# A change to a kernel

A Trainium2 kernel in raw Bass. Each change is traced through the code before it is run; then its result is given, and at the end why.

## The inputs

The reference program's inputs, by name, type and shape:

~~~text
x: float32 [12500, 64]
src: int32 [200000]
dst: int32 [200000]
edge_attr_64: float32 [200000, 64]
edge_attr_8: float32 [200000, 8]
L0_gnn_eps: float32 [1]
L0_gnn_W1: float32 [64, 128]
L0_gnn_b1: float32 [128]
L0_gnn_gamma1: float32 [128]
L0_gnn_beta1: float32 [128]
L0_gnn_W2: float32 [128, 64]
L0_gnn_b2: float32 [64]
L0_gnn_gamma2: float32 [64]
L0_gnn_beta2: float32 [64]
L1_gnn_W1: float32 [136, 64]
L1_gnn_b1: float32 [64]
L1_gnn_W2: float32 [64, 64]
L1_gnn_b2: float32 [64]
L2_gnn_W_self1: float32 [64, 64]
L2_gnn_W_neigh1: float32 [64, 64]
L2_gnn_b1: float32 [64]
L2_gnn_W_self2: float32 [64, 64]
L2_gnn_W_neigh2: float32 [64, 64]
L2_gnn_b2: float32 [64]
L3_gnn_W: float32 [64, 64]
L3_gnn_b: float32 [64]
~~~

## The kernel

This version passes the check below. Parts that the changes do not touch are left out, as marked.

~~~python
from contextlib import ExitStack
import numpy as np
import concourse.bass as bass
import concourse.mybir as mybir
F32 = mybir.dt.float32
BF16 = mybir.dt.bfloat16
FP8 = mybir.dt.float8e4
I16 = mybir.dt.int16
I32 = mybir.dt.int32
ALU = mybir.AluOpType
ACT = mybir.ActivationFunctionType
AX = mybir.AxisListType
P = 128
NODES, EDGES, D = 12500, 200000, 64
WINDOWS = -(-NODES // P)
TILES = 8
GROUP = P * TILES
GROUPS = -(-EDGES // GROUP)
SLOTS = 4
ROUNDS = GROUPS // SLOTS
CHUNKS = 7
# ... lines 22 to 25 left out
SCHED = 4
COUNTS = (1 << 24) - 1
EDGE_F = 8
PAIR = 2 * D
PARTS = 3
PAIR_END = WINDOWS + 2
ATTR_PIECE = EDGE_F * GROUPS * GROUP // P // ROUNDS
EPS = 1e-5
CELL_TILES = 21
# ... lines 35 to 38 left out
CAP = 32
SLOT_TILES = 25
SLOTS_OF = SLOT_TILES + 1
PAGES = 4 * SLOT_TILES
PICK = 4
BANK_TILES = 5
CELL_ROW = WINDOWS * CAP // 4
PAIR_ROW = SLOTS_OF * P
AT_PAST = 4 * CELLS + 8
SPILL_WORDS = CELLS * 3 * D // 2
# ... lines 49 to 56 left out
assert CELLS * CELL_EDGES >= EDGES and CELLS <= P and 4 * CAP == P and CELL_EDGES <= MARK
# ... lines 58 to 60 left out
def build(nc, a):
    ctx = ExitStack()
    with ctx:
        def sb(name, shape, dt=F32):
            return ctx.enter_context(nc.sbuf_tensor(name, shape, dt))
        def sem(name):
            return ctx.enter_context(nc.semaphore(name))
# ... lines 68 to 71 left out
        split_words = PAIR_END * PARTS * D // 2
        split = wide[:, 0:split_words].bitcast(BF16).rearrange("p (w i d) -> p w i d", i=PARTS, d=D)
        store = sb("store", [P, WINDOWS * D + ARENA])
        x, arena = store[:, 0:WINDOWS * D].rearrange("p (w d) -> p w d", d=D), store[:, WINDOWS * D:]
        spill = store[:, 0:SPILL_WORDS].bitcast(BF16).rearrange("p (g n) -> p g n", n=PARTS * D)
# ... lines 77 to 82 left out
        rows_b = carve(SLOTS * TILES * PARTS * D // 2).bitcast(BF16).rearrange("p (s j n) -> p s j n", s=SLOTS, j=TILES)
# ... lines 84 to 87 left out
        attr = wide[0:PARTS * PARTS * EDGE_F, split_words:split_words + SLOTS * GROUP // 2].bitcast(BF16)
# ... lines 89 to 94 left out
        value = [carve(TILES * PARTS * (D + 1) // 2).bitcast(BF16).rearrange("p (j i d) -> p j i d", j=TILES, i=PARTS)
                 for _ in range(SLOTS)]
        next_id = sb("next_id", [P, 1])
        slot_dst = wide[:, split_words:split_words + CELLS * SLOTS_OF]
# ... lines 99 to 119 left out
        w_l1p = sb("w_l1p", [EDGE_F, PARTS, D], BF16)
        w_l1s = sb("w_l1s", [PARTS * PARTS * EDGE_F, D], BF16)
        w_sq = sb("w_sq", [P, 6, D])
        col = sb("col", [P, 8])
        ps_all = ctx.enter_context(nc.psum_tensor("ps_all", [P, 4096], F32))
        ps_turn, ps_out = ps_all[:, 0:1024], ps_all[:, 1024:3072]
        ps_sum = ps_all[:, 3072:4096].rearrange("p (b n) -> p b n", b=2)
# ... lines 127 to 130 left out
        table_b = nc.dram_tensor("table_b", (P * WINDOWS, PARTS * D), BF16, kind="Internal").ap()
        x_d = nc.dram_tensor("x_d", (P, WINDOWS, D), F32, kind="Internal").ap()
        cells_d = nc.dram_tensor("cells_d", (CELLS, P, CELL_ROW), F32, kind="Internal").ap()
        lows_d = nc.dram_tensor("lows_d", (CELLS, WINDOWS * CAP), BF16, kind="Internal").ap()
        pairs_d = nc.dram_tensor("pairs_d", (CELLS, P, PAIR_ROW), F32, kind="Internal").ap()
        past_d = nc.dram_tensor("past_d", (2, P, CELLS * CELL_TILES), F32, kind="Internal").ap()
        attr_d = nc.dram_tensor("attr_d", (PARTS, EDGE_F, GROUPS, GROUP), BF16, kind="Internal").ap()
# ... lines 138 to 140 left out
        def hold(eng, s, value):
            eng.wait_ge(s, value)
            eng.sem_inc(s_tick, 1)
# ... lines 144 to 164 left out
        def setup():
# ... lines 166 to 202 left out
            with nc.Block() as block:
                @block.sync
                def _(sp):
                    for to, of in edge_loads:
                        sp.dma_start(to, of).then_inc(s_edges, 16)
                    for to, of in loads:
                        sp.dma_start(to, of).then_inc(s_load, 16)
# ... lines 210 to 214 left out
                    for i in range(PARTS):
                        for j in range(PARTS):
                            at = (i * PARTS + j) * EDGE_F
                            sp.dma_start(w_l1s[at:at + EDGE_F, :], w_l1p[:, j, :]).then_inc(s_w_store, 16)
                    sp.wait_ge(s_sched, 16)
                    sp.wait_ge(s_w_store, 16 * PARTS * PARTS)
                @block.scalar
                def _(act):
                    act.wait_ge(s_load, 16 * len(loads))
                    nc.scalar.copy(w_l1p[:, 0, :], w_l1e[:, :]).then_inc(s_w_act, 1)
                    act.wait_ge(s_w_dve, 1)
                    nc.scalar.copy(w_l1p[:, 1, :], w_l1e[:, :]).then_inc(s_w_act, 1)
                @block.gpsimd
                def _(pool):
# ... lines 229 to 244 left out
                    for b in range(SLOTS):
                        for i in range(PARTS):
# ... lines 247 to 287 left out
        def prepare_table(norm, parts_of, stored, keep=False):
# ... lines 289 to 300 left out
            with nc.Block() as block:
                @block.vector
                def _(dve):
# ... lines 304 to 318 left out
                    if n_parts:
                        for b, w in enumerate(both):
                            dve.wait_ge(s_act, act0 + n_sq + b + 1)
                            link(nc.vector.tensor_tensor(agg[:, w, 0:D], parts_of[:, w, :], split[:, w, 0, :],
                                                         ALU.subtract))
                        for b, w in enumerate(both):
                            dve.wait_ge(s_act, act0 + n_sq + b + 3)
                            link(nc.vector.tensor_tensor(split[:, w, 2, :], agg[:, w, 0:D], split[:, w, 1, :],
                                                         ALU.subtract))
                @block.scalar
                def _(act):
# ... lines 330 to 337 left out
                    if n_parts:
                        for b, w in enumerate(both):
                            if norm:
                                act.wait_ge(s_dve, dve0 + n_begin + 4 + 2 * (b + 1))
                            nc.scalar.copy(split[:, w, 0, :], parts_of[:, w, :]).then_inc(s_act, 1)
                        for b, w in enumerate(both):
                            act.wait_ge(s_dve, dve0 + n_norm + b + 1)
                            nc.scalar.copy(split[:, w, 1, :], agg[:, w, 0:D]).then_inc(s_act, 1)
                @block.gpsimd
                def _(pool):
                    if n_parts:
                        nc.gpsimd.memset(split[:, WINDOWS:PAIR_END, :, :], 0.0)
                @block.sync
                def _(sp):
# ... lines 352 to 354 left out
                    for b, w in enumerate(both):
                        if stored == "parts":
                            sp.wait_ge(s_dve, dve0 + n_norm + 3 + b)
                            sp.dma_start(table_b.rearrange("(p w) n -> p w n", p=P)[:, w, :],
                                         split[:, w, :, :].rearrange("p w i d -> p w (i d)")).then_inc(s_parts, 16)
# ... lines 360 to 365 left out
        def edge_pass(tag, kind):
# ... lines 367 to 374 left out
            attr_parts = onehot_t[0][:, :, :].rearrange("p j n -> p (j n)")[:, 0:PARTS * ATTR_PIECE].rearrange(
                "p (i n) -> p i n", i=PARTS)
            attr_of = a["edge_attr_8"].rearrange("f g e -> (f g e)").rearrange("(p n) -> p n", p=P)
            attr_to = attr_d.rearrange("i f g e -> i (f g e)").rearrange("i (p n) -> p i n", p=P)
            def attr_copies(act, g0, r):
                if r == 0:
                    hold(act, s_attr_out, g0 * (16 // SLOTS) + 16)
                    hold(act, s_attr_in, g0 * (16 // SLOTS) + 16)
                    nc.scalar.copy(attr_parts[:, 0, :], attr_rest).then_inc(s_attr_act, 2)
                if r == 1:
                    hold(act, s_attr_dve, g0 + 2)
                    nc.scalar.copy(attr_parts[:, 1, :], attr_rest).then_inc(s_attr_act, 2)
                if r == 3:
                    hold(act, s_attr_dve, g0 + 4)
                    at = g0 * (ATTR_PIECE // SLOTS)
                    act.dma_start(attr_to[:, :, bass.ds(at, ATTR_PIECE)], attr_parts).then_inc(s_attr_out, 16)
                    if there(g0, r, 1):
                        act.dma_start(attr_rest, attr_of[:, bass.ds(at + ATTR_PIECE, ATTR_PIECE)]).then_inc(s_attr_in, 16)
# ... lines 393 to 407 left out
            s_done = only(all_, "s_done")
# ... lines 409 to 417 left out
            def schedules(eng, g0, lo, hi):
                regs = [eng.alloc_register(f"word_{nc.next_id()}") for _ in range((hi - lo) * SCHED)]
                eng.load(regs, sched[0:1, bass.ds((g0 + lo) * SCHED, (hi - lo) * SCHED)])
                of = {}
                for k in range(lo, hi):
                    at = (k - lo) * SCHED
                    of[k] = (eng.snap(regs[at], donate=True, min_val=0, max_val=WINDOWS - 1),
                             eng.snap(regs[at + 1], donate=True, min_val=1, max_val=PAIR_END - 1),
                             eng.snap(regs[at + 2], donate=True, min_val=1 - WINDOWS, max_val=GROUPS * (WINDOWS + 1)),
                             eng.snap(regs[at + 3], donate=True, min_val=1 - WINDOWS, max_val=GROUPS * (WINDOWS + 1)))
                return of
            def over_groups(eng, body, before, words=None):
                if before:
                    of = schedules(eng, -SLOTS, SLOTS, words[1]) if words and words[1] > SLOTS else {}
                    for g in range(-before, 0):
                        body(-SLOTS, g % SLOTS, of)
                with eng.Fori(0, ROUNDS - 1) as it:
                    of = schedules(eng, it * SLOTS, *words) if words else {}
                    for r in range(SLOTS):
                        body(it * SLOTS, r, of)
                of = schedules(eng, GROUPS - SLOTS, *words) if words else {}
                for r in range(SLOTS):
                    body(GROUPS - SLOTS, r, of)
            def there(g0, r, k):
                return not isinstance(g0, int) or 0 <= g0 + r + k < GROUPS
# ... lines 443 to 447 left out
            with nc.Block() as block:
# ... lines 449 to 459 left out
                def _(sp):
                    def load(g0, r, _):
                        g = g0 + r
                        sp.wait_ge(s_side_free, g0 + r + 1)
                        if mlp:
                            sp.dma_start(side_i[:, r, :], a["dst_rows"][bass.ds(g, 1), :].to_broadcast(
                                [P, GROUP])).then_inc(s_side[r], 16)
                            for i in range(PARTS):
                                at = i * PARTS * EDGE_F
                                sp.dma_start(
                                    attr[at:at + PARTS * EDGE_F, r, :],
                                    attr_d[i:i + 1, :, bass.ds(g, 1), :].rearrange("i f o e -> i f (o e)").to_broadcast(
                                        [PARTS, EDGE_F, GROUP])).then_inc(s_side[r], 16)
# ... lines 473 to 476 left out
                side_count = 16 * (1 + PARTS) if mlp else 16
                @block.scalar
                def _(act):
# ... lines 480 to 482 left out
                    def parts(g0, r, _):
                        if features and there(g0, r, 0):
                            attr_copies(act, g0, r)
                        if there(g0, r, 2):
                            slot = (r + 2) % SLOTS
                            act.wait_ge(s_rest, g0 + (r + 3))
                            nc.scalar.copy(value[slot][:, :, 1, 0:D], rows_f[:, slot, :, :]).then_inc(s_mid, 1)
                        if there(g0, r, 3):
# ... lines 491 to 496 left out
                            else:
                                nc.scalar.copy(value[slot][:, :, 0, 0:D], v).then_inc(s_high, 1)
# ... lines 499 to 502 left out
                def _(dve):
                    for _ in range(SLOTS):
                        dve.sem_inc(s_side_free, 1)
                    for _ in range(2):
                        dve.sem_inc(s_done, 1)
# ... lines 508 to 512 left out
                    def build(k, g, w, signal, placed, count):
# ... lines 514 to 517 left out
                        for j in range(TILES):
                            last = nc.vector.tensor_scalar(onehots[:, k, j, :], lanes[:, :], place[:, j:j + 1], None,
                                                           ALU.is_equal)
                        last.then_inc(signal, 2)
                    def add_up(k, w, offset):
                        reach(dve, s_sum, offset + w + 1)
                        reach(dve, s_add, offset + w)
                        to = agg[:, bass.ds(w, 2), 0:width]
                        nc.vector.tensor_tensor(
                            to, ps_pair[k][:, 0:2 * width].rearrange("p (b d) -> p b d", b=2), to, ALU.add).then_inc(s_add, 2)
# ... lines 528 to 533 left out
                    def body(g0, r, of):
                        if there(g0, r, 1):
                            build((r + 1) % 2, g0 + (r + 1), of[r + 1][0], s_hot, s_place, g0 + (r + 2))
                        if there(g0, r, 2):
# ... lines 538 to 541 left out
                        if there(g0, r, 0):
                            low, end, offset, more = of[r]
# ... lines 544 to 548 left out
                            dve.sem_inc(s_done, 1)
                        if features and there(g0, r, 0):
                            attr_subtract(dve, g0, r)
                        if mlp and there(g0, r, 4):
                            low4, end4, offset4, _ = of[r + 4]
# ... lines 554 to 558 left out
                        if there(g0, r, 3):
# ... lines 560 to 562 left out
                            if mlp:
                                _, end3, offset3, _ = of[r + 3]
# ... lines 565 to 569 left out
                        if there(g0, r, 2):
# ... lines 571 to 575 left out
                        if there(g0, r, 3):
# ... lines 577 to 580 left out
                def _(pe):
                    def segment(g0, r, of):
                        low, end, offset, more = of[r]
                        hold(pe, s_value, g0 + (r + 1))
                        hold(pe, s_done, g0 + (r + 1))
                        hold(pe, s_hot, g0 * 2 + (2 * r + 2))
                        with pe.Fori(low, end, 2) as w:
                            reach(pe, s_hot_more, more + w)
                            for b in range(2):
                                for j in range(TILES):
                                    for i in range(PARTS):
                                        last = nc.tensor.matmul(
# ... lines 593 to 595 left out
                                last.then_inc(s_sum, 1)
                    def hidden(g0, r, of):
                        low, end, offset, _ = of[r + 4]
                        hold(pe, s_side[r], filled(g0, r, 4, side_count))
                        if there(g0, r, 2):
# ... lines 601 to 605 left out
                        with pe.Fori(low, end, 2) as w:
                            for b in range(2):
                                reach(pe, s_hot_t, offset + w + b)
                                for i in range(PARTS):
                                    for j in range(TILES):
                                        last = nc.tensor.matmul(
                                            ps_hid[:, r % 2, j * D:(j + 1) * D], onehot_t[b][:, j, :],
                                            split[:, bass.ds(w + b, 1), i, :].rearrange("p o d -> p (o d)"),
                                            start=False, stop=True, skip_group_check=True)
                                last.then_inc(s_dest, 1)
                    def body(g0, r, of):
                        if there(g0, r, 0):
                            segment(g0, r, of)
                        if mlp and there(g0, r, 4):
                            hidden(g0, r, of)
                    over_groups(pe, body, 4 if mlp else 0, (0, 8 if mlp else 4))
        def over_cells(eng, body, before=0, after=0, step=CELL_STEP):
# ... lines 623 to 632 left out
        def cells_setup():
# ... lines 634 to 653 left out
            at = [0]
            def room(n):
                at[0] += n
                return arena[:, at[0] - n:at[0]]
# ... lines 658 to 661 left out
            rank_hot = room(CELL_TILES * CAP // 2).bitcast(BF16).rearrange("p (t r) -> p t r", r=CAP)
            slots = [room(CELL_TILES * CAP * 3 // 2).bitcast(BF16).rearrange("p (t v r) -> p t v r", v=3, r=CAP)
                     for _ in range(2)]
            spot_low, spot_high, spot_int = room(CELL_TILES), room(CELL_TILES), room(CELL_TILES).bitcast(I32)
            low_hot = [room(CELL_TILES * CAP // 2).bitcast(BF16).rearrange("p (t r) -> p t r", r=CAP) for _ in range(2)]
# ... lines 667 to 669 left out
            lows = [room(CAP // 2).bitcast(BF16)[0:WINDOWS, :] for _ in range(2)]
            low_rows = [room(WINDOWS * CAP // 2).bitcast(BF16) for _ in range(2)]
            rows = [room(CELL_ROW) for _ in range(4)]
            cells_b, spots_b, both_b = (room(n).bitcast(BF16) for n in (PAGES // 2, 8, CAP // 2))
            assert at[0] <= ARENA
            ps_rank = ps_all[:, 0:2560].rearrange("p (b n) -> p b n", n=512)
            ps_sums = ps_all[:, 2560:2560 + 4 * PAGES + CELL_TILES]
            ps_low, ps_slot = ps_all[0:WINDOWS, 3072:3072 + CAP], ps_all[:, 3584:3584 + SLOT_TILES + 4]
            ps_cells, ps_spots = ps_all[0:2 * CAP, 3072 + CAP:3072 + CAP + PAGES], ps_all[0:CAP, 3328:3328 + 16]
# ... lines 679 to 683 left out
            with nc.Block() as block:
# ... lines 685 to 700 left out
                def _(dve):
# ... lines 702 to 718 left out
                    link(nc.vector.tensor_tensor(both_b[0:2 * CAP, :], same_b[0:2 * CAP, 0:CAP], same_b[0:2 * CAP, CAP:2 * CAP],
# ... lines 720 to 737 left out
            with nc.Block() as block:
                @block.vector
                def _(dve):
                    def spill_slots(it, r):
# ... lines 742 to 752 left out
                        nc.vector.tensor_scalar(spot_int, spot_int, CAP - 1, None, ALU.bitwise_and).then_inc(s_spot_int, 1)
# ... lines 754 to 760 left out
                        nc.vector.tensor_tensor(
                            low_hot[r % 2], lanes[:, 0:CAP].unsqueeze(1).to_broadcast([P, CELL_TILES, CAP]),
                            over(spot_low, CAP), ALU.is_equal)
                        hold(dve, s_spot, (g0 + r) * 4 + 3)
                        nc.vector.tensor_tensor(
                            high_hot, lanes[:, 0:P].rearrange("p (j r) -> p r j", r=CAP)[:, 0:1, :].to_broadcast(
# ... lines 767 to 772 left out
                    def body(it, r):
                        g0 = it * step
                        if within(it, r, 0, step):
# ... lines 776 to 787 left out
                            nc.vector.tensor_scalar(over_cap[r % 2], top, MARK + CAP, None, ALU.is_ge).then_inc(s_over, 1)
# ... lines 789 to 791 left out
                            nc.vector.tensor_tensor(
                                rank_hot, lanes[:, 0:CAP].unsqueeze(1).to_broadcast([P, CELL_TILES, CAP]),
                                over(rank, CAP), ALU.is_equal).then_inc(s_rank_hot, 1)
# ... lines 795 to 797 left out
                            nc.vector.tensor_tensor(
                                slots[r % 2], rank_hot.unsqueeze(2).to_broadcast([P, CELL_TILES, 3, CAP]),
                                values[:, here, 0:3].unsqueeze(3).to_broadcast([P, CELL_TILES, 3, CAP]),
# ... lines 801 to 819 left out
                def _(pe):
                    def body(it, r):
                        g0 = it * step
                        if within(it, r, 0, step):
# ... lines 824 to 826 left out
                            to = ps_sums[:, at_over:at_over + CELL_TILES]
                            last = nc.tensor.matmul(to, upper_b, now, start=True, stop=False, skip_group_check=True)
                            for t in range(CELL_TILES - 1):
                                last = nc.tensor.matmul(
                                    to[:, t + 1:], ones_b, now[:, t:t + 1].to_broadcast([P, CELL_TILES - 1 - t]),
                                    start=False, stop=True, skip_group_check=True)
                            if not within(it, r, 1, step):
                                last.then_inc(s_sums, 1)
                        if within(it, r, 1, step):
                            cells = cell_of[(r + 1) % 4]
                            hold(pe, s_cell, g0 + (r + 2))
                            for b in range(4):
                                for t in range(b * BANK_TILES, (b + 1) * BANK_TILES):
                                    last = nc.tensor.matmul(
                                        ps_sums[:, b * PAGES:(b + 1) * PAGES], same_b, cells[:, t, :],
                                        start=(t == 0 and not within(it, r, 0, step)), stop=True, skip_group_check=True)
                            last.then_inc(s_sums, 1)
# ... lines 844 to 856 left out
                            for b in range(4):
                                for lo in range((b + 1) * BANK_TILES, CELL_TILES, BANK_TILES):
                                    end = min(lo + BANK_TILES, CELL_TILES)
                                    last = nc.tensor.matmul(
# ... lines 861 to 863 left out
                            last.then_inc(s_prefix, 1)
                        if within(it, r, -2, step):
# ... lines 866 to 868 left out
                            for j in range(4):
                                nc.tensor.matmul(ps_slot[j * CAP:(j + 1) * CAP, 0:SLOT_TILES], both_b[0:2 * CAP, :],
                                                 cells_b[0:2 * CAP, :].rearrange("p (q j) -> p j q", j=4)[:, j, :],
                                                 start=True, stop=True, skip_group_check=True)
                            for j in range(4):
                                last = nc.tensor.matmul(ps_slot[j * CAP:(j + 1) * CAP, SLOT_TILES:SLOT_TILES + 4],
                                                        same_b[0:CAP, 0:CAP], spots_b[0:CAP, j * 4:(j + 1) * 4],
                                                        start=False, stop=True, skip_group_check=True)
                            last.then_inc(s_spread, 1)
                        if within(it, r, -1, step):
# ... lines 879 to 887 left out
                            for t in range(CELL_TILES):
                                last = nc.tensor.matmul(ps_spots, low_hot[k][:, t, :],
                                                        spot_of[k][:, t, :, :].rearrange("p j v -> p (j v)"),
                                                        start=False, stop=True, skip_group_check=True)
                            last.then_inc(s_mats, 1)
                    over_cells(pe, body, 1, 2, step)
                @block.scalar
                def _(act):
                    def body(it, r):
                        g0 = it * step
                        if within(it, r, 0, step) or within(it, r, 1, step):
# ... lines 899 to 905 left out
                            nc.scalar.copy(sums[(r + 1) % 2][:, lo:hi], ps_sums[:, lo:hi]).then_inc(s_summed, 1)
                        if within(it, r, -2, step):
                            hold(act, s_spread, g0 + (r - 1))
                            nc.scalar.copy(slot_dst[:, bass.ds((g0 + (r - 2)) * SLOTS_OF, SLOT_TILES)], ps_slot[:, 0:SLOT_TILES])
                            nc.scalar.copy(spilled[:, bass.ds((g0 + (r - 2)) * 4, 4)],
                                           ps_slot[:, SLOT_TILES:SLOT_TILES + 4]).then_inc(s_row, 1)
                        if within(it, r, -1, step):
# ... lines 913 to 915 left out
                            nc.scalar.copy(lows[(r - 1) % 2], ps_low).then_inc(s_lows, 1)
                            nc.scalar.copy(cells_b[0:2 * CAP, :], ps_cells)
                            nc.scalar.copy(spots_b[0:CAP, :], ps_spots).then_inc(s_taken, 1)
                    over_cells(act, body, 1, 2, step)
                @block.sync
                def _(sp):
                    sp.dma_start(past_d[1:2, :, :].rearrange("o p e -> p (o e)"), scratch_f).then_inc(s_target, 16)
                    def body(it, r):
                        g0 = it * step
                        if within(it, r, 0, step):
                            hold(sp, s_lows, g0 + (r + 1))
                            sp.dma_start(lows_d[bass.ds(g0 + r, 1), :].rearrange("o (w r) -> w (o r)", r=CAP),
# ... lines 928 to 931 left out
                            sp.dma_start(low_rows[r % 2], lows_d[bass.ds(g0 + r, 1), :].to_broadcast(
                                [P, WINDOWS * CAP])).then_inc(s_low_rows[r % 2], 16)
# ... lines 934 to 943 left out
            ps_before, ps_words = ps_all[0:n, 0:2], ps_all[0:1, 512:512 + (SCHED + 1) * P]
            with nc.Block() as block:
# ... lines 946 to 957 left out
                def _(dve):
# ... lines 959 to 970 left out
                    of = spilled.rearrange("p (g v) -> p v g", v=4)
                    link(nc.vector.tensor_tensor(slot_dst.rearrange("p (g s) -> p s g", s=SLOTS_OF)[:, SLOT_TILES, :],
                                                 of[:, 1, :], of[:, 2, :], ALU.add))
                    link(nc.vector.scalar_tensor_tensor(out=own, in0=of[:, 0, :], scalar=float(WINDOWS), in1=of[:, 3, :],
# ... lines 975 to 978 left out
                    sp.dma_start(past_d[0:1, :, :].rearrange("o p e -> p (o e)"), past).then_inc(s_shown, 16)
                    sp.wait_ge(s_shown, 16)
        cell_sems = []
        def cell_pass(start=None, bring=False, make=True):
            names = ("gathered", "evicted", "done", "place", "place_more", "hot", "hot_more", "sum", "sum_more", "add_more", "add",
                     "ones", "clear", "rest_dve", "rest_pe", "rest_own", "landed0", "landed1", "kept0", "kept1", "brought0", "brought1", "spilled", "past_in")
            if not cell_sems:
                cell_sems.extend(sem(f"s_cell_{n}") for n in names)
            (s_gathered, s_evicted, s_done, s_place, s_place_more, s_hot, s_hot_more, s_sum, s_sum_more, s_add_more, s_add,
             s_ones, s_clear, s_rest_dve, s_rest_pe, s_rest_own, *in_twos, s_spilled, s_past_in) = cell_sems
            s_cell, s_kept, s_brought = (in_twos[i:i + 2] for i in (0, 2, 4))
            s_fetched = [again(f"s_fetched{k}", 16 * len(range(k, CELLS, 4))) for k in range(4)]
            at = [SPILL_WORDS - WINDOWS * D]
            def room(n):
                at[0] += n
                return arena[:, at[0] - n:at[0]]
            gather_hot = [v.bitcast(FP8) for v in (room(CELL_ROW), turned[:, 1, 0:CELL_ROW])]
            pair_words = [room(PAIR_ROW) for _ in range(3)]
            pairs_hot = [v.bitcast(BF16).rearrange("p (q n) -> p q n", n=2 * P) for v in pair_words]
            picked = [room(SLOT_TILES * PARTS * D // 2).bitcast(BF16).rearrange("p (q n) -> p q n", n=PARTS * D)
                      for _ in range(2)]
            place = [turned[:, 1, CELL_ROW + k * SLOTS_OF:CELL_ROW + (k + 1) * SLOTS_OF] for k in range(3)]
            assert at[0] <= ARENA, at
            rest_sums = turned[:, 0, 0:P]
            sums = [rest_sums[:, k * D:(k + 1) * D] for k in range(2)]
            rest_ones, rest_diag = turned[:, 0, P:2 * P], turned[:, 0, 2 * P:3 * P]
            rest_hot = turned[:, 0, 3 * P:3 * P + P // 2].bitcast(BF16)
            rest_rows = turned[:, 0, 4 * P:4 * P + PARTS * D // 2].bitcast(BF16)
            rest_to = turned[:, 0, 5 * P:6 * P].bitcast(BF16)
            rest_place, rest_from = turned[:, 0, 6 * P:6 * P + 1], turned[:, 0, 6 * P + 1:6 * P + 2]
            ps_pick = [ps_all[:, k * 1024:k * 1024 + PICK * 256].rearrange("p (q n) -> p q n", n=256) for k in range(2)]
# ... lines 1010 to 1016 stand in the diff
                        eng.snap(regs[1], donate=donate, min_val=1, max_val=WINDOWS),
                        eng.snap(regs[2], donate=donate, min_val=1 - WINDOWS, max_val=most),
                        eng.snap(regs[3], donate=donate, min_val=1 - WINDOWS, max_val=most))
            def over_rounds(eng, body):
                rounds = CELLS // CELL_STEP
                regs = [eng.alloc_register(f"cell_word_{nc.next_id()}") for _ in range(SCHED + 1)]
                def words():
                    low, end, more, pairs = ranged(eng, regs[0:SCHED], False)
                    return low, end, more, pairs, eng.snap(regs[SCHED], min_val=0, max_val=WINDOWS - 1)
                def following(it, r):
                    def load():
                        eng.load(regs, sched[0:1, bass.ds(it * (CELL_STEP * SCHED) + (r + 1) * SCHED, SCHED + 1)])
                    return load
                eng.load(regs[SCHED:SCHED + 1], sched[0:1, 0:1])
                body(-1, CELL_STEP - 1, [None] * SCHED + [eng.snap(regs[SCHED], min_val=0, max_val=WINDOWS - 1)],
                     following(-1, CELL_STEP - 1))
                with nc.Fori(0, rounds, engines=[eng.engine], hint_back_edge=True) as it:
                    for r in range(CELL_STEP):
                        body(it, r, words(), following(it, r))
                for r in range(CELLS - rounds * CELL_STEP):
                    body(rounds, r, words(), following(rounds, r))
            def there(it, r, k):
                return within(it, r, k, CELL_STEP)
            def one_more(eng, n):
                eng.reg_add(n, n, 1)
                return n
            def segment(to, k, half, rows, spill, tiles):
                for q in tiles:
                    last = nc.tensor.matmul(to, pairs_hot[k][:, q, half * P:(half + 1) * P],
                                            rows[:, q, :] if q < SLOT_TILES else spill,
                                            start=(q == 0), stop=True, skip_group_check=True)
                return last
            def reduce_visit(of, k):
                return nc.vector.tensor_reduce(sums[k], of.rearrange("p (i d) -> p d i", i=PARTS), AX.X, ALU.add)
            def add_visit(w, k):
                to = agg[:, bass.ds(w, 1), 0:D].rearrange("p o d -> p (o d)")
                return nc.vector.tensor_tensor(to, sums[k], to, ALU.add)
            with nc.Block() as block:
                @block.gpsimd
                def _(pool):
# ... lines 1057 to 1062 left out
                    for g in range(CELLS):
                        if g >= SPILL_AHEAD:
                            pool.wait_ge(s_gathered, (g - SPILL_AHEAD) * n_pick + 1)
                        nc.gpsimd.indirect_dma_start(
                            spill[:, g, :], None, table_b,
                            bass.IndirectOffsetOnAxis(ap=spill_row[:, g:g + 1], axis=0)).then_inc(s_fetched[g % 4][0], 16)
                        if g >= 3:
                            fetched(g - 3)
                    for g in range(CELLS - 3, CELLS):
                        fetched(g)
                @block.sync
                def _(sp):
                    def body(it, r):
                        if within(it, r, -2, CELL_STEP):
                            hold(sp, s_gathered, (it * CELL_STEP + (r - 1)) * n_pick)
                        if within(it, r, 0, CELL_STEP):
                            sp.dma_start(gather_hot[r % 2].bitcast(F32), cells_d[bass.ds(it * CELL_STEP + r, 1), :, :].rearrange(
                                "o p n -> p (o n)")).then_inc(s_cell[r % 2], 16)
                        if within(it, r, -1, CELL_STEP):
                            k = (r - 1) % 2
                            kept = pairs_d[bass.ds(it * CELL_STEP + (r - 1), 1), :, :].rearrange("o p n -> p (o n)")
                            if make:
                                hold(sp, s_hot, (it * CELL_STEP + r) * 2)
                                sp.dma_start(kept, pair_words[k]).then_inc(s_kept[k], 16)
                            else:
                                if within(it, r, -3, CELL_STEP):
                                    hold(sp, s_gathered, (it * CELL_STEP + (r - 1)) * n_pick + 1)
                                sp.dma_start(pair_words[k], kept).then_inc(s_brought[k], 16)
                    over_cells(sp, body, 0, 1)
                    if make:
                        for k in range(2):
                            sp.wait_ge(s_kept[k], 16 + 16 * len(range(k, CELLS, 2)))
                @block.scalar
                def _(act):
                    for _ in range(2):
# ... lines 1098 to 1111 stand in the diff
                    for _ in range(2):
                        dve.sem_inc(s_done, 1)
                        dve.sem_inc(s_add_more, 1)
                    for k in range(2):
                        dve.sem_inc(s_kept[k], 16)
                        nc.vector.memset(picked[k][2 * CAP:P, SLOT_TILES - 1, :], 0.0).then_inc(s_clear, 1)
                    if start is None:
                        nc.vector.memset(agg[:, :, :], 0.0).then_inc(s_add, 1)
                    else:
                        nc.vector.memset(agg[:, WINDOWS:PAIR_END, :], 0.0)
                        nc.vector.tensor_copy(agg[:, 0:WINDOWS, 0:D], start[:, :, :]).then_inc(s_add, 1)
                    def build(k, g, w, placed, n_placed, signal):
                        nc.vector.tensor_scalar(place[k], slot_dst[:, bass.ds(g * SLOTS_OF, SLOTS_OF)], first[:, bass.ds(w, 1)],
                                                1.0, ALU.subtract, ALU.subtract).then_inc(placed, 2)
                        reach(dve, placed, n_placed)
                        for q in range(SLOTS_OF):
                            last = nc.vector.tensor_scalar(pairs_hot[k][:, q, :], lanes[:, :], place[k][:, q:q + 1], None,
                                                           ALU.is_equal)
                        last.then_inc(signal, 2)
                    def add_up(of, w, k, added, signal, count):
                        reach(dve, s_add, added)
                        reduce_visit(of, k).then_inc(signal, 1)
                        reach(dve, signal, count)
                        add_visit(w, k).then_inc(s_add, 1)
                    def body(it, r, words, following):
                        g0 = it * CELL_STEP
                        g = g0 + r
                        low, end, more, pairs, low1 = words
                        if there(it, r, 0):
                            with dve.If(low + 2 < end):
                                build(2, g, low + 2, s_place_more, pairs + (low + 2), s_hot_more)
                        if there(it, r, 1):
                            if make:
                                k = (r + 1) % 2
                                if within(it, r, -1, CELL_STEP):
                                    hold(dve, s_kept[k], it * 16 + (r + 1) * 16)
                                build(k, g0 + (r + 1), low1, s_place, g0 * 2 + (2 * r + 4), s_hot)
                            following()
                        if not there(it, r, 0):
                            return
                        hold(dve, s_sum, g0 + (r + 1))
                        add_up(ps_first[r % 2], low, 0, (more + low) + (g0 + (r + 1)), s_done, g0 + (r + 3))
                        with dve.If(low + 1 < end):
                            reach(dve, s_sum_more, more + (low + 1))
                            add_up(ps_extra[0], low + 1, 1, (more + low) + (g0 + (r + 1)), s_add_more, more + (low + 3))
                        with dve.If(low + 2 < end):
                            with dve.Fori(low + 2, end, 2) as w:
                                reach(dve, s_sum_more, more + w)
                                add_up(ps_extra[1], w, 0, (more + w) + g, s_add_more, more + (w + 2))
                                with dve.If(w + 1 < end):
                                    reach(dve, s_sum_more, more + (w + 1))
                                    add_up(ps_extra[0], w + 1, 1, (more + w) + (g0 + (r + 1)), s_add_more, more + (w + 3))
                                with dve.If(w + 2 < end):
                                    build(2, g, w + 2, s_place_more, pairs + (w + 2), s_hot_more)
                    over_rounds(dve, body)
# ... lines 1167 to 1191 stand in the diff
                                if c == 0:
                                    if make:
                                        hold(pe, s_hot, (g0 + (r + 1)) * 2)
                                    else:
# ... lines 1196 to 1207 stand in the diff
                        last.then_inc(s_sum, 1)
                        every = range(SLOTS_OF)
                        with pe.If(low + 1 < end):
                            reach(pe, s_add_more, more + (low + 2))
                            segment(ps_extra[0], k, 1, picked[k], rows_of, every).then_inc(s_sum_more, 1)
                        with pe.If(low + 2 < end):
                            with pe.Fori(low + 2, end, 2) as w:
                                reach(pe, s_hot_more, pairs + w)
                                reach(pe, s_add_more, more + w)
                                segment(ps_extra[1], 2, 0, picked[k], rows_of, every).then_inc(s_sum_more, 1)
                                with pe.If(w + 1 < end):
                                    reach(pe, s_add_more, more + (w + 1))
                                    segment(ps_extra[0], 2, 1, picked[k], rows_of, every).then_inc(s_sum_more, 1)
                    over_rounds(pe, body)
            def past_pass():
                past_source, past_target = (pair_words[k][:, 0:CELLS * CELL_TILES] for k in range(2))
                ps_pair = ps_all[:, 2048:2048 + 2 * PARTS * D]
                def if_any(eng):
                    some = eng.alloc_register(f"cell_past_{nc.next_id()}")
                    eng.load([some], sched[0:1, AT_PAST + CELLS:AT_PAST + CELLS + 1])
                    return eng.If(eng.snap(some, donate=True, min_val=0, max_val=P * (WINDOWS * P + 1)) > 0)
                def for_past(eng, body):
                    words = [eng.alloc_register(f"cell_past_word_{nc.next_id()}") for _ in range(SCHED + 1)]
                    with eng.Fori(0, CELLS) as g:
                        eng.load(words[:SCHED], sched[0:1, bass.ds(g * SCHED, SCHED)])
                        eng.load(words[SCHED:], sched[0:1, bass.ds(g + AT_PAST, 1)])
                        low, end, _, _ = ranged(eng, words[:SCHED])
                        with eng.If(eng.snap(words[SCHED], donate=True, min_val=0, max_val=P * (WINDOWS * P + 1)) > 0):
                            body(g, low, end)
                    eng.sem_inc(s_tick, 1)
                with nc.Block() as block:
                    @block.gpsimd
# ... lines 1240 to 1242 left out
                    def _(sp):
                        with if_any(sp):
                            for i, to in enumerate((past_source, past_target)):
                                sp.dma_start(to, past_d[i:i + 1, :, :].rearrange("o p e -> p (o e)")).then_inc(s_past_in, 16)
                    @block.vector
                    def _(dve):
# ... lines 1249 to 1258 left out
                        def past_slots(g, low, end):
                            with dve.Fori(g * CELL_TILES, (g + 1) * CELL_TILES) as e:
# ... lines 1261 to 1268 left out
                                with dve.Fori(low, end, 2) as w:
# ... lines 1270 to 1273 left out
                                    own(nc.vector.tensor_reduce(
                                        rest_sums, ps_pair.rearrange("p (b i d) -> p b d i", b=2, i=PARTS), AX.X, ALU.add))
                                    to = agg[:, bass.ds(w, 2), 0:D]
                                    own(nc.vector.tensor_tensor(to, rest_sums.rearrange("p (b d) -> p b d", b=2), to, ALU.add))
# ... lines 1278 to 1281 left out
                    def _(pe):
# ... lines 1283 to 1287 left out
                        def past_slots(g, low, end):
                            def pick(w, begin):
                                asked()
                                nc.tensor.matmul(ps_rest, rest_hot, split[:, w, :, :].rearrange("p o i d -> p (o i d)"),
                                                 start=begin, stop=True, skip_group_check=True).then_inc(s_rest_pe, 1)
                            with pe.Fori(0, CELL_TILES):
# ... lines 1294 to 1299 left out
                                with pe.Fori(low, end, 2):
                                    asked()
                                    for b in range(2):
                                        last = nc.tensor.matmul(
                                            ps_pair[:, b * PARTS * D:(b + 1) * PARTS * D], rest_to[:, b * P:(b + 1) * P],
                                            rest_rows, start=(b == 0), stop=True, skip_group_check=True)
                                    last.then_inc(s_rest_pe, 1)
# ... lines 1307 to 1322 left out
        def node_stage(weights, width, prepare, prepare_links, finish, finish_links):
# ... lines 1324 to 1328 left out
            s_done, done0 = again("s_stage_done", CHUNKS + room)
            with nc.Block() as block:
                @block.vector
                def _(dve):
                    for _ in range(room):
                        dve.sem_inc(s_done, 1)
# ... lines 1335 to 1337 left out
                    def end(c, k, count):
                        hold(dve, s_prod, c + (prod0 + 1))
                        finish(linker(dve, s_dve, count), c, part_b[k], results(width, k))
                        dve.sem_inc(s_done, 1)
# ... lines 1342 to 1351 left out
                def _(act):
                    def step(c, k):
                        act.wait_ge(s_ps, c + (ps0 + 1))
                        nc.scalar.copy(turned[:, k, :], ps_parts[k][:, 0:PAIRS * P]).then_inc(s_turned, 1)
                    in_pairs(act, step, CHUNKS)
                @block.tensor
                def _(pe):
                    def turn(c, k):
                        hold(pe, s_part, c + (part0 + 1))
                        for q in range(PAIRS):
                            last = nc.tensor.transpose(
                                ps_parts[k][:, q * P:(q + 1) * P],
                                part_a[k][:, 2 * q:2 * q + 2, :].rearrange("p w d -> p (w d)"), ident[:, :])
                        last.then_inc(s_ps, 1)
                    def multiply(c, k):
                        hold(pe, s_turned, c + (turned0 + 1))
                        hold(pe, s_done, c + (done0 + 1))
                        to = results(width, k)
                        for w in range(CW):
                            half = slice((w % 2) * D, (w % 2) * D + D)
                            last = nc.tensor.matmul(to[:, w % 2, w // 2, :],
                                                    turned[half, k, (w // 2) * P:(w // 2 + 1) * P], weights[half, :],
                                                    start=True, stop=True)
                        last.then_inc(s_prod, 1)
# ... lines 1376 to 1414 left out
        def gin_nodes():
# ... lines 1416 to 1420 left out
            with nc.Block() as block:
# ... lines 1422 to 1443 left out
                def _(pe):
                    def turn(c, k):
                        hold(pe, s_part, c + 1)
                        for q in range(PAIRS):
                            last = nc.tensor.transpose(
                                ps_parts[k][:, q * P:(q + 1) * P],
                                part_a[k][:, 2 * q:2 * q + 2, :].rearrange("p w d -> p (w d)"), ident[:, :])
                        last.then_inc(s_ps, 1)
                    def multiply(c, k):
                        hold(pe, s_turned, c + 1)
                        for b in range(2):
                            hold(pe, s_y, c * 2 + (b + 1))
                            half = slice(b * D, b * D + D)
                            for lo in range(0, n_turn, n_out):
                                hi = min(lo + n_out, n_turn)
                                last = nc.tensor.matmul(ps_half[:, b, lo:hi], w_l0a[half, :], turned[half, k, lo:hi],
                                                        start=True, stop=True)
                            last.then_inc(s_prod, 1)
# ... lines 1462 to 1468 left out
                def _(act):
                    act.sem_inc(s_y, 1)
                    act.sem_inc(s_y, 1)
                    def copy(c, k):
                        act.wait_ge(s_ps, c + 1)
                        nc.scalar.copy(turned[:, k, :], ps_parts[k][:, 0:n_turn]).then_inc(s_turned, 1)
# ... lines 1475 to 1481 left out
                    def step(c, k):
                        copy(c + 1, 1 - k)
                        take(c)
                    copy(0, 0)
# ... lines 1486 to 1521 left out
            with nc.Block() as block:
# ... lines 1523 to 1532 left out
                def _(pe):
                    def step(c, k):
                        hold(pe, s_staged, c + 1)
                        hold(pe, s_x, c + 1)
                        for w in range(CW):
                            last = nc.tensor.transpose(ps_half[:, k, w * D:(w + 1) * D],
                                                       staged[k][:, w * P:(w + 1) * P], ident[0:D, 0:D])
                        last.then_inc(s_back, 1)
# ... lines 1541 to 1554 left out
        def batch_norm(tag, rows_, at):
            s_stat, s_dve, s_act = sem(f"s_bn_stat{tag}"), sem(f"s_bn_dve{tag}"), sem(f"s_bn_act{tag}")
            y = wide[0:rows_, :]
            with nc.Block() as block:
                @block.vector
                def _(dve):
# ... lines 1561 to 1569 left out
                    link(nc.vector.tensor_tensor(bn[0:rows_, 1:2], bn[0:rows_, 0:1], col[0:rows_, at:at + 1], ALU.mult))
                    link(nc.vector.tensor_tensor(bn[0:rows_, 2:3], moments[0:rows_, 0:1], bn[0:rows_, 1:2], ALU.mult))
                    link(nc.vector.tensor_tensor(bn[0:rows_, 3:4], col[0:rows_, at + 1:at + 2], bn[0:rows_, 2:3],
# ... lines 1573 to 1696 left out
~~~

## The check

Each version is built for the chip and then run in the instruction-level simulator with its race detector on. The run must end, and the outputs must be finite and agree with the reference within bounds. A version can fail by a data race, a semaphore race, a deadlock, NaN or inf, wrong values, a read of memory that it has not written, or a refusal by the build. The simulator fills memory that was never written with NaN and refuses most reads of bytes that still belong to an earlier tile.

## Change 1, to the kernel above

~~~diff
--- before.py
+++ after.py
@@ -1010,7 +1010,9 @@
             ps_visit = [ps_all[:, 2048 + 512 * k:2048 + 512 * k + PARTS * D] for k in range(4)]
             ps_first, ps_extra = ps_visit[0:2], ps_visit[2:4]
             ps_spread, ps_rest = ps_all[:, 0:P], ps_all[:, 512:512 + PARTS * D]
-            n_pick = -(-SLOT_TILES // PICK)
+            ps_last = [ps_all[0:2 * CAP, at + PARTS * D:at + 2 * PARTS * D] for at in (2048, 2560)]
+            chunks = SLOT_TILES // PICK
+            n_pick = chunks + 1
             def ranged(eng, regs, donate=True):
                 most = CELLS * (WINDOWS + 1)
                 return (eng.snap(regs[0], donate=donate, min_val=0, max_val=WINDOWS - 1),
@@ -1098,14 +1100,14 @@
                         act.sem_inc(s_evicted, 1)
                     def body(it, r):
                         g0 = it * CELL_STEP
-                        for c in range(n_pick):
-                            hold(act, s_gathered, (g0 + r) * n_pick + (c + 1))
-                            of = ps_pick[(r + c) % 2][:, :, 0:PARTS * D]
-                            if c < n_pick - 1:
-                                nc.scalar.copy(picked[r % 2][:, c * PICK:(c + 1) * PICK, :], of).then_inc(s_evicted, 1)
-                            else:
+                        for c in range(chunks):
+                            hold(act, s_gathered, (g0 + r) * n_pick + (c + 1 + (c > 3)))
+                            nc.scalar.copy(picked[r % 2][:, c * PICK:(c + 1) * PICK, :],
+                                           ps_pick[c % 2][:, :, 0:PARTS * D]).then_inc(s_evicted, 1)
+                            if c == 3:
+                                hold(act, s_gathered, (g0 + r) * n_pick + 5)
                                 nc.scalar.copy(picked[r % 2][0:2 * CAP, SLOT_TILES - 1, :],
-                                               of[0:2 * CAP, 0, :]).then_inc(s_evicted, 1)
+                                               ps_last[r % 2]).then_inc(s_evicted, 1)
                     over_cells(act, body)
                 @block.vector
                 def _(dve):
@@ -1167,25 +1169,27 @@
                 @block.tensor
                 def _(pe):
                     pe.wait_ge(s_clear, 2)
+                    def pick_window(k, w, to):
+                        return nc.tensor.matmul(to[w % 4 * CAP:(w % 4 + 1) * CAP, :], gather_hot[k][:, w * CAP:(w + 1) * CAP],
+                                                split[:, w, :, :].rearrange("p i d -> p (i d)"), start=True, stop=True)
                     def gather(it, r, c):
                         k, g = (r + 1) % 2, it * CELL_STEP + (r + 1)
                         if c == 0:
                             hold(pe, s_cell[k], (it * (CELL_STEP // 2) + ((r + 1) // 2 + 1)) * 16)
                         hold(pe, s_evicted, g * n_pick + (c + 1))
-                        for q in range(PICK):
-                            for j in range(4):
-                                w = (c * PICK + q) * 4 + j
-                                if w < WINDOWS:
-                                    last = nc.tensor.matmul(
-                                        ps_pick[(r + 1 + c) % 2][j * CAP:(j + 1) * CAP, q, 0:PARTS * D],
-                                        gather_hot[k][:, w * CAP:(w + 1) * CAP],
-                                        split[:, w, :, :].rearrange("p i d -> p (i d)"), start=True, stop=True)
+                        for w in range(c * PICK * 4, (c + 1) * PICK * 4):
+                            last = pick_window(k, w, ps_pick[c % 2][:, w // 4 - c * PICK, 0:PARTS * D])
                         last.then_inc(s_gathered, 1)
+                        if c == 3:
+                            hold(pe, s_done, g + 1)
+                            for w in range(chunks * PICK * 4, WINDOWS):
+                                last = pick_window(k, w, ps_last[k])
+                            last.then_inc(s_gathered, 1)
                     def body(it, r, words, following):
                         g0 = it * CELL_STEP
                         k = r % 2
                         low, end, more, pairs, _ = words
-                        for c in range(n_pick):
+                        for c in range(chunks):
                             if there(it, r, 1):
                                 gather(it, r, c)
                             if there(it, r, 0):
@@ -1196,12 +1200,12 @@
                                         hold(pe, s_brought[k], it * 16 + 16)
                                     hold(pe, s_done, g0 + (r + 1))
                                     rows_of = spill[:, bass.ds(g0 + r, 1), :].rearrange("p o n -> p (o n)")
-                                if c == n_pick - 1:
+                                hold(pe, s_evicted, (g0 + r) * n_pick + (7 if c < 4 else c + 4))
+                                if c == chunks - 1:
                                     hold(pe, s_spilled, g0 + (r + 1))
-                                hold(pe, s_evicted, (g0 + r) * n_pick + (c + 3))
                                 last = segment(ps_first[k], k, 0, picked[k], rows_of,
-                                               range(c * PICK, (c + 1) * PICK if c < n_pick - 1 else SLOTS_OF))
-                            if c == n_pick - 2 and there(it, r, 1):
+                                               range(c * PICK, (c + 1) * PICK if c < chunks - 1 else SLOTS_OF))
+                            if c == chunks - 2 and there(it, r, 1):
                                 following()
                         if not there(it, r, 0):
                             return
~~~

### Trace

1. The hunks in order.
   - Hunk 1 adds `ps_last`: partitions 0:64, columns 2240:2432 and 2752:2944 of `ps_all`. It also adds `chunks = 25 // 4 = 6` and sets `n_pick = 7`.
   - Hunk 2 alters the ScalarE eviction: six chunk copies from `ps_pick[c % 2]`, and the last tile from `ps_last[r % 2]` after chunk 3. It touches `s_gathered` and `s_evicted`.
   - Hunk 3 adds `pick_window`, rewrites `gather`, adds a wait on `s_done`, and makes the body loop run over `chunks`.
   - Hunk 4 alters the `s_evicted` wait of `segment`, the final range of q and the place of `following()`.

2. Constants and banks. WINDOWS = ceil(12500/128) = 98. The old `n_pick` was ceil(25/4) = 7 and the new one is 6 + 1 = 7, so every unchanged multiple of `n_pick` keeps its value. A bank is 512 fp32. `ps_pick[0]` is banks 0-1, `ps_pick[1]` banks 2-3, `ps_first` banks 4 and 5, `ps_extra` banks 6 and 7. `ps_first[0]` takes columns 2048:2240 and `ps_last[0]` 2240:2432, disjoint inside bank 4; bank 5 is alike. So `ps_last[k]` shares a bank and quadrants 0 and 1 with `ps_first[k]`. That is the place to test.

3. Shapes. For chunk c, w runs from 16c to 16c+15 and `w // 4 - c * PICK` gives 0..3. For c=5, w ends at 95. The remainder is w = 96, 97, with `w % 4` = 0 and 1, landing on partitions 0:32 and 32:64 of `ps_last[k]`, each [32, 192]. The copy goes from [64, 192] to `picked[r % 2][0:64, 24, :]`, which matches. Rows 64:128 of tile 24 come from the `memset` with `s_clear`, and `pe.wait_ge(s_clear, 2)` stands. ScalarE may read PSUM and write SBUF.

4. Count of `s_gathered`. Per cell PE gives chunks 0..3 → 1..4, the last tile → 5, chunks 4, 5 → 6, 7. ScalarE waits for `c + 1 + (c > 3)`: 1, 2, 3, 4, then 5, then 6, 7. All match. The sync engine's `(it * CELL_STEP + (r - 1)) * n_pick` means all seven of cell g-2 before `gather_hot[r % 2]` is reloaded. The seventh is chunk 5, which PE issues last; the Trainium skill's TensorE page says that matmuls start and complete in program order, so the w = 96, 97 reads are over as well.

5. Count of `s_evicted`, which ScalarE starts at 2. After cell g's chunks 0..3 it is 7g+3..7g+6, after the last tile 7g+7, after chunks 4 and 5 7g+8 and 7g+9. Does `hold(pe, s_evicted, g * n_pick + (c + 1))` free the right buffer?
   - c=0 needs chunk 4 of cell g-1: 2+7(g-1)+6 = 7g+1, as waited.
   - c=1 needs chunk 5 of g-1: 7g+2, as waited.
   - c=2 needs chunk 0: 7g+3.
   - c=3 needs chunk 1: 7g+4.
   - c=4 needs chunk 2: 7g+5.
   - c=5 needs chunk 3: 7g+6.

   All six agree. The parity moved from `(r + 1 + c) % 2` to `c % 2` on both engines, which fits six chunks per cell.

6. The wait of `segment`: for c < 4 it is 7g+7, so chunks 0..3 and the last tile are out; c=4 gives 7g+8, c=5 gives 7g+9. Each covers the tiles it reads. At c=5 the range is 20..25: tiles 20..24 and the spill at q=25. Tile 24 was out at 7g+7, and `s_spilled` is still awaited before that chunk. `rows_of` is set at c=0. The order of q is unchanged, so `start` falls only on q=0.

7. Suspicion: does a `start=True` into `ps_last[k]` clear the bits of an open `ps_first[k]` sum? In the trip for cell G, `gather` works on cell G+1 with k = (G+1) % 2, while `segment` sums into `ps_first[G % 2]`. One is bank 4, the other bank 5. The group in the gather's bank is that of G-1, already complete. In trip G+1 the q=0 matmul clears bits in the bank holding `ps_last[k]`, but not the data, and by then the tile has been copied out (step 6). Nothing accumulates in `ps_last`. No harm arises.

8. Suspicion: a bank collision with VectorE, which reduces `ps_first[k]` of cell G-1 in the bank where PE writes `ps_last[k]` for cell g = G+1. The code holds `s_done >= g + 1`. VectorE raises `s_done` by 2 first and by 1 on each `reduce_visit` of `ps_first`, one per cell; g+1 therefore means g-1 reductions, cells 0..g-2 = 0..G-1. The increment is on the reduce itself, so its read has finished. For g = 0 and 1 the waits are 1 and 2, met by the initial two. `add_visit` reads SBUF `sums`, not PSUM.

9. Suspicion: ScalarE reads `ps_last[k]` of cell g while PE writes `ps_first[k]` of the same cell, same bank. That is the `s_evicted >= 7g+7` wait at c=0, which the old c+3 form (7g+3) would not have met; the new 7 does, and 7g+7 is exactly the last-tile copy. ScalarE is strict FIFO, so no later copy stands in for it. The next write of `ps_last[k]`, for cell g+2, comes after those segments on PE. VectorE reads `ps_first[k]` of cell g only after `s_sum`. The bank has one user at a time.

10. Suspicion: deadlock through the new `s_done` wait. In trip G PE waits at c=3 for VectorE's reduction of G-1. That needs `s_sum` of G-1, incremented in trip G-1, and VectorE's earlier build of cell G, which needs `s_kept` of G-2 from the sync engine. The sync engine's body for G-1 needs `s_gathered` 7(G-2) and `s_hot` of G-2, all past. ScalarE meanwhile waits for 5 only after chunk 3, and PE's chunks 4 and 5 need 7g+5 and 7g+6, which chunks 2 and 3 supply. In the preliminary trip, cell 0 needs `s_done >= 1`. No cycle. The last cell has no gather and runs only segments.

11. Reuse of `picked[r % 2]`: ScalarE writes after `s_gathered` 7g+1, from trip g-1, after every matmul of trip g-2, extra visits included. `following()` at c=4 still precedes the extras; the words use `ranged(eng, ..., False)` snaps, without donation, and these were already used after the reload. The `s_spilled` wait still follows all seven gathers of G+1, so its supply from the Pool queue is unaltered.

12. Weighing. Counts, banks and operand shapes all agree, and the lines left out between the hunks decide none of them. The riskiest access is the write of `ps_last[k]` beside `ps_first[k]` in one bank; `hold(pe, s_done, g + 1)` orders it behind VectorE, and the 7 in the `s_evicted` wait orders ScalarE's read before the next sum. The forecast is a pass.

Verdict before the run: it passes the check (chance of passing: 90 in 100).

### Result

The version passed the check. It also gave the right result on a Trainium2 chip.

## Why change 1 passed

A near version failed with a data race:

~~~text
PsumBankConflict: PSUM bank conflict (core 0): DVE READ(ps_all) and the earlier Activation READ(ps_all) both use PSUM bank 7, partitions 0-31, and nothing orders them: the earlier instruction is Activation instruction #1941 and engine DVE is only synchronized with Activation instructions through #1938.
Prior Instruction I-21987 : ACT TensorCopy out=[dt.bfloat16@store_set+40544:[[45544, 64], [1, 192]]] in=[dt.float32@ps_all_set+3776:[[4096, 64], [1, 192]]]  update:S[s_cell_evicted]++1
[cut]
~~~

From that version to this one:

~~~diff
--- before.py
+++ after.py
@@ -1011,5 +1011,5 @@
             ps_first, ps_extra = ps_visit[0:2], ps_visit[2:4]
             ps_spread, ps_rest = ps_all[:, 0:P], ps_all[:, 512:512 + PARTS * D]
-            ps_last = ps_all[0:2 * CAP, 3584 + PARTS * D:3584 + 2 * PARTS * D]
+            ps_last = [ps_all[0:2 * CAP, at + PARTS * D:at + 2 * PARTS * D] for at in (2048, 2560)]
             chunks = SLOT_TILES // PICK
             n_pick = chunks + 1
@@ -1102,10 +1102,11 @@
                         g0 = it * CELL_STEP
                         for c in range(chunks):
-                            hold(act, s_gathered, (g0 + r) * n_pick + (c + 1 + (c > 0)))
+                            hold(act, s_gathered, (g0 + r) * n_pick + (c + 1 + (c > 3)))
                             nc.scalar.copy(picked[r % 2][:, c * PICK:(c + 1) * PICK, :],
                                            ps_pick[c % 2][:, :, 0:PARTS * D]).then_inc(s_evicted, 1)
-                            if c == 0:
-                                hold(act, s_gathered, (g0 + r) * n_pick + 2)
-                                nc.scalar.copy(picked[r % 2][0:2 * CAP, SLOT_TILES - 1, :], ps_last).then_inc(s_evicted, 1)
+                            if c == 3:
+                                hold(act, s_gathered, (g0 + r) * n_pick + 5)
+                                nc.scalar.copy(picked[r % 2][0:2 * CAP, SLOT_TILES - 1, :],
+                                               ps_last[r % 2]).then_inc(s_evicted, 1)
                     over_cells(act, body)
                 @block.vector
@@ -1176,11 +1177,12 @@
                         if c == 0:
                             hold(pe, s_cell[k], (it * (CELL_STEP // 2) + ((r + 1) // 2 + 1)) * 16)
-                        hold(pe, s_evicted, g * n_pick + (c + 1 + (c > 1) + (c > 2)))
+                        hold(pe, s_evicted, g * n_pick + (c + 1))
                         for w in range(c * PICK * 4, (c + 1) * PICK * 4):
                             last = pick_window(k, w, ps_pick[c % 2][:, w // 4 - c * PICK, 0:PARTS * D])
                         last.then_inc(s_gathered, 1)
-                        if c == 0:
+                        if c == 3:
+                            hold(pe, s_done, g + 1)
                             for w in range(chunks * PICK * 4, WINDOWS):
-                                last = pick_window(k, w, ps_last)
+                                last = pick_window(k, w, ps_last[k])
                             last.then_inc(s_gathered, 1)
                     def body(it, r, words, following):
@@ -1199,5 +1201,5 @@
                                     hold(pe, s_done, g0 + (r + 1))
                                     rows_of = spill[:, bass.ds(g0 + r, 1), :].rearrange("p o n -> p (o n)")
-                                hold(pe, s_evicted, (g0 + r) * n_pick + (c + 3 + (c > 0)))
+                                hold(pe, s_evicted, (g0 + r) * n_pick + (7 if c < 4 else c + 4))
                                 if c == chunks - 1:
                                     hold(pe, s_spilled, g0 + (r + 1))
~~~

The last tile now lands in `ps_last[k]`, in the same bank as `ps_first[k]`: columns 2240:2432 beside 2048:2240 in bank 4, and 2752:2944 beside 2560:2752 in bank 5. Three engines use those banks, so order must hold per bank, not per column.

Two lines keep it. `hold(pe, s_done, g + 1)` makes PE wait for VectorE's reduction of cell g-2 from that bank before writing the tile. `hold(pe, s_evicted, (g0 + r) * n_pick + (7 if c < 4 else c + 4))` makes PE wait for ScalarE's copy of the tile before it sums into `ps_first[k]`; VectorE reads that sum only after `s_sum`, so its read also follows the copy.

The near version put `ps_last` at column 3584 + 192 = 3776, in bank 7, which is `ps_extra[1]`. The message shows the ScalarE copy reading 64 partitions and 192 columns from 3776, and a VectorE read of bank 7, likely the reduction of `ps_extra[1]` in `add_up`. In the near version PE gathers the last tile of cell G+2 right after chunk 0 in trip G+1, while VectorE may still be reducing the extra visits of cell G, and no printed wait joins ScalarE's copy of that tile with that reduction. The rule, that two engines' reads of one bank and quadrant collide, stands in the message and in the Trainium skill's PSUM page.

The trace in hindsight. The forecast was right. Steps 8 and 9 decided it: `s_done >= g + 1` counts g-1 reductions, cells 0 to g-2, and 7g+7 is the last-tile copy. Step 5 is inexact where it gives the old parity as `(r + 1 + c) % 2` on both engines: that was PE's index, and ScalarE's was `(r + c) % 2`. Both name the same buffer for a given cell, because PE gathers cell r+1 while ScalarE's r is the cell itself, so the outcome does not change. Step 11 holds: the call of `following()` moved from c = 5 (`n_pick - 2`) to c = 4 (`chunks - 2`), and both stand before the extras. The other recounted numbers agree: 2+7(g-1)+6 = 7g+1, 7g+8, 7g+9. The result settles the collision and deadlock doubts of steps 8 to 10 in the simulator; the chip run gave right values.

To carry over. When a PSUM region moves into a bank that another accumulation uses, check for each pair of engines, reads against reads included, that a wait orders their accesses to the bank, and recount the semaphore values at that wait.
